# GAT step: routed-FFN weight loads moved into its sync stream, and the per-head neighbour broadcasts rescheduled on the tensor engine

A Trainium2 kernel in raw Bass, reviewed for correctness before it was run.

## The reference

~~~python
import numpy as np
import jax
import jax.numpy as jnp
def _softmax(x, axis=-1):
    return jax.nn.softmax(x, axis=axis)
def _gelu(x):
    return jax.nn.gelu(x, approximate=True)
def _silu(x):
    return jax.nn.silu(x)
def _sigmoid(x):
    return jax.nn.sigmoid(x)
def _layernorm(x, axis=-1, eps=1e-05):
    m = jnp.mean(x, axis=axis, keepdims=True)
    v = jnp.var(x, axis=axis, keepdims=True)
    return (x - m) / jnp.sqrt(v + eps)
def _scatter_add(tgt, idx, src, axis=0):
    return tgt.at[idx].add(src)
def _segment_sum(src, seg, n):
    return jax.ops.segment_sum(src, seg, n)
kernel_name = 'mk_xattn_ffn_d2_seqx_r4_2618ff'
def setup_inputs(seed: int=0):
    np.random.seed(seed)
    _w = jnp.asarray
    def _rec_inputs():
        import jax
        import jax.numpy as jnp
        _rk = jax.random.key(seed)
        x = 0.01048 + 0.1018 * jax.random.normal(jax.random.fold_in(_rk, 1), (4, 512, 512), jnp.float32)
        _lenS = 512 - jax.random.randint(jax.random.fold_in(_rk, 7), (4,), 0, max(1, 512 // 4) + 1, jnp.int32)
        _lenS2 = 512 - jax.random.randint(jax.random.fold_in(_rk, 8), (4,), 0, max(1, 512 // 4) + 1, jnp.int32)
        _ctx_512P = jax.random.normal(jax.random.fold_in(_rk, 11), (4, 16, 128), jnp.float32)
        _ctx_512c = jax.random.dirichlet(jax.random.fold_in(_rk, 511), 0.3 * jnp.ones((16,), jnp.float32), (4, 512))
        _ctx_512t = jnp.einsum('bsk,bkd->bsd', _ctx_512c, _ctx_512P)
        _ctx_512t = _ctx_512t * jax.lax.rsqrt(jnp.mean(jnp.square(_ctx_512t)) + 1e-12) * 0.953939
        ctx_512 = -0.000292821 + 1.00034 * (_ctx_512t + 0.3 * jax.random.normal(jax.random.fold_in(_rk, 611), (4, 512, 128), jnp.float32))
        return (x, ctx_512)
    x, ctx_512 = _rec_inputs()
    def _L0_xattn_setup():
        import jax, jax.numpy as jnp
        import numpy as np
        LRELU_ALPHA = 0.2
        MASK_VAL = -10000000000.0
        B, N, F_IN = (4, 512, 128)
        H, F_OUT = (8, 64)
        F_HID = H * F_OUT
        def gat_layer(x, adj, W, a_self, a_neigh, b):
            feat = jnp.einsum('nf,hfo->hno', x, W)
            attn_self = jnp.einsum('hno,ho->hn', feat, a_self)
            attn_neigh = jnp.einsum('hno,ho->hn', feat, a_neigh)
            e = attn_self[:, :, None] + attn_neigh[:, None, :]
            e = jax.nn.leaky_relu(e, LRELU_ALPHA)
            e = e + MASK_VAL * (1.0 - adj)[None, :, :]
            alpha = jax.nn.softmax(e, axis=-1)
            out = jnp.einsum('hnm,hmo->hno', alpha, feat) + b[:, None, :]
            out = jnp.transpose(out, (1, 0, 2)).reshape(out.shape[1], -1)
            return jax.nn.elu(out)
        key = jax.random.key(seed)
        ks = jax.random.split(key, 10)
        feats = jax.random.normal(ks[0], (B, N, F_IN), dtype=jnp.float32)
        a = (jax.random.uniform(ks[1], (B, N, N)) < 0.01).astype(jnp.float32)
        adj = jnp.maximum(a, jnp.eye(N, dtype=jnp.float32)[None])
        s0 = 1.0 / np.sqrt(F_IN)
        s1 = 1.0 / np.sqrt(F_HID)
        return {'feats': feats, 'adj': adj, 'W0': jax.random.normal(ks[2], (H, F_IN, F_OUT), dtype=jnp.float32) * s0, 'a_self0': jax.random.normal(ks[3], (H, F_OUT), dtype=jnp.float32) * 0.1, 'a_neigh0': jax.random.normal(ks[4], (H, F_OUT), dtype=jnp.float32) * 0.1, 'b0': jnp.zeros((H, F_OUT), dtype=jnp.float32), 'W1': jax.random.normal(ks[5], (H, F_HID, F_OUT), dtype=jnp.float32) * s1, 'a_self1': jax.random.normal(ks[6], (H, F_OUT), dtype=jnp.float32) * 0.1, 'a_neigh1': jax.random.normal(ks[7], (H, F_OUT), dtype=jnp.float32) * 0.1, 'b1': jnp.zeros((H, F_OUT), dtype=jnp.float32)}
    _L0_xattn_all = _L0_xattn_setup()
    _L0_xattn_in = {k: v for k, v in _L0_xattn_all.items() if k in ('W0', 'a_self0', 'a_neigh0', 'b0', 'W1', 'a_self1', 'a_neigh1', 'b1')}
    del _L0_xattn_all
    def _L0_ffn_setup():
        import jax, jax.numpy as jnp
        import numpy as np
        B, S, D = (4, 1024, 512)
        DFF = 4 * D
        SKIP = 0.125
        key = jax.random.key(seed)
        ks = jax.random.split(key, 4)
        s_in = 1.0 / np.sqrt(D).astype(np.float32)
        s_ff = 1.0 / np.sqrt(DFF).astype(np.float32)
        return {'x': jax.random.normal(ks[0], (B, S, D), jnp.float32), 'Wr': jax.random.normal(ks[1], (D, 1), jnp.float32) * s_in, 'br': jnp.zeros((1,), jnp.float32), 'W1': jax.random.normal(ks[2], (D, DFF), jnp.float32) * s_in, 'b1': jnp.zeros((DFF,), jnp.float32), 'W2': jax.random.normal(ks[3], (DFF, D), jnp.float32) * s_ff, 'b2': jnp.zeros((D,), jnp.float32)}
    _L0_ffn_all = _L0_ffn_setup()
    _L0_ffn_in = {k: v for k, v in _L0_ffn_all.items() if k in ('Wr', 'br', 'W1', 'b1', 'W2', 'b2')}
    del _L0_ffn_all
    def _L1_xattn_setup():
        import jax, jax.numpy as jnp
        import numpy as np
        B, S, L = (2, 256, 256)
        DIM_Q, H, K, D_C, D_CQ, R = (512, 16, 128, 128, 384, 64)
        def _rope_tables(seq_len, dim, dtype):
            inv_freq = 1.0 / 10000.0 ** (jnp.arange(0, dim, 2, dtype=dtype) / dim)
            t = jnp.arange(seq_len, dtype=dtype)
            freqs = t[:, None] * inv_freq[None, :]
            sin = jnp.repeat(jnp.sin(freqs), 2, axis=-1)
            cos = jnp.repeat(jnp.cos(freqs), 2, axis=-1)
            return (sin, cos)
        def _rotate_half(x):
            h = x.shape[-1] // 2
            return jnp.concatenate([-x[..., h:], x[..., :h]], axis=-1)
        key = jax.random.key(seed)
        ks = jax.random.split(key, 8)
        s_in = 1.0 / np.sqrt(DIM_Q)
        s_k = 1.0 / np.sqrt(K)
        s_cq = 1.0 / np.sqrt(D_CQ)
        s_c = 1.0 / np.sqrt(D_C)
        return {'hidden_q': jax.random.normal(ks[0], (B, S, DIM_Q), jnp.float32), 'kv_c': jax.random.normal(ks[1], (B, L, D_C), jnp.float32), 'Wq': jax.random.normal(ks[2], (H * K, DIM_Q), jnp.float32) * s_in, 'w_kc_q': jax.random.normal(ks[3], (H, K, D_CQ), jnp.float32) * s_k, 'w_kc_kv': jax.random.normal(ks[4], (H, K, D_C), jnp.float32) * s_k, 'W_qr': jax.random.normal(ks[5], (H, D_CQ, R), jnp.float32) * s_cq / np.sqrt(R), 'W_kr': jax.random.normal(ks[6], (H, D_C, R), jnp.float32) * s_c, 'Wo': jax.random.normal(ks[7], (DIM_Q, H * K), jnp.float32) * s_k}
    _L1_xattn_all = _L1_xattn_setup()
    _L1_xattn_in = {k: v for k, v in _L1_xattn_all.items() if k in ('Wq', 'w_kc_q', 'w_kc_kv', 'W_qr', 'W_kr', 'Wo')}
    del _L1_xattn_all
    def _L1_ffn_setup():
        import jax, jax.numpy as jnp
        import numpy as np
        HIDDEN = 512
        INTER = 2048
        SCALE = 64.0
        def fwht(x):
            orig_shape = x.shape
            n = orig_shape[-1]
            x = x.reshape(-1, n)
            h = 1
            while h < n:
                x = x.reshape(-1, n // (2 * h), 2, h)
                a, b = (x[:, :, 0, :], x[:, :, 1, :])
                x = jnp.stack([a + b, a - b], axis=2).reshape(-1, n)
                h *= 2
            return (x / jnp.sqrt(jnp.asarray(n, x.dtype))).reshape(orig_shape)
        key = jax.random.key(seed)
        ks = jax.random.split(key, 8)
        inp = jax.random.normal(ks[0], (4, 512, HIDDEN), dtype=jnp.float32)
        SU_ug = jnp.where(jax.random.bernoulli(ks[1], 0.5, (HIDDEN,)), 1.0, -1.0).astype(jnp.float32)
        SU_dp = jnp.where(jax.random.bernoulli(ks[2], 0.5, (INTER,)), 1.0, -1.0).astype(jnp.float32)
        Wscale_ug = jax.random.uniform(ks[3], (2 * INTER,), jnp.float32, 0.5, 1.5)
        Wscale_dp = jax.random.uniform(ks[4], (HIDDEN,), jnp.float32, 0.5, 1.5)
        W_up = jax.random.normal(ks[5], (INTER, HIDDEN), dtype=jnp.float32) * 0.02
        W_gate = jax.random.normal(ks[6], (INTER, HIDDEN), dtype=jnp.float32) * 0.02
        W_down = jax.random.normal(ks[7], (HIDDEN, INTER), dtype=jnp.float32) * 0.02
        return {'input': inp, 'SU_ug': SU_ug, 'SU_dp': SU_dp, 'Wscale_ug': Wscale_ug, 'Wscale_dp': Wscale_dp, 'W_up': W_up, 'W_gate': W_gate, 'W_down': W_down}
    _L1_ffn_all = _L1_ffn_setup()
    _L1_ffn_in = {k: v for k, v in _L1_ffn_all.items() if k in ('SU_ug', 'SU_dp', 'Wscale_ug', 'Wscale_dp', 'W_up', 'W_gate', 'W_down')}
    del _L1_ffn_all
    return {'x': x, 'ctx_512': ctx_512, 'L0_xattn_W0': _L0_xattn_in['W0'], 'L0_xattn_a_self0': _L0_xattn_in['a_self0'], 'L0_xattn_a_neigh0': _L0_xattn_in['a_neigh0'], 'L0_xattn_b0': _L0_xattn_in['b0'], 'L0_xattn_W1': _L0_xattn_in['W1'], 'L0_xattn_a_self1': _L0_xattn_in['a_self1'], 'L0_xattn_a_neigh1': _L0_xattn_in['a_neigh1'], 'L0_xattn_b1': _L0_xattn_in['b1'], 'L0_ffn_Wr': _L0_ffn_in['Wr'], 'L0_ffn_br': _L0_ffn_in['br'], 'L0_ffn_W1': _L0_ffn_in['W1'], 'L0_ffn_b1': _L0_ffn_in['b1'], 'L0_ffn_W2': _L0_ffn_in['W2'], 'L0_ffn_b2': _L0_ffn_in['b2'], 'L1_xattn_Wq': _L1_xattn_in['Wq'], 'L1_xattn_w_kc_q': _L1_xattn_in['w_kc_q'], 'L1_xattn_w_kc_kv': _L1_xattn_in['w_kc_kv'], 'L1_xattn_W_qr': _L1_xattn_in['W_qr'], 'L1_xattn_W_kr': _L1_xattn_in['W_kr'], 'L1_xattn_Wo': _L1_xattn_in['Wo'], 'L1_ffn_SU_ug': _L1_ffn_in['SU_ug'], 'L1_ffn_SU_dp': _L1_ffn_in['SU_dp'], 'L1_ffn_Wscale_ug': _L1_ffn_in['Wscale_ug'], 'L1_ffn_Wscale_dp': _L1_ffn_in['Wscale_dp'], 'L1_ffn_W_up': _L1_ffn_in['W_up'], 'L1_ffn_W_gate': _L1_ffn_in['W_gate'], 'L1_ffn_W_down': _L1_ffn_in['W_down']}
def reference(x, ctx_512, L0_xattn_W0, L0_xattn_a_self0, L0_xattn_a_neigh0, L0_xattn_b0, L0_xattn_W1, L0_xattn_a_self1, L0_xattn_a_neigh1, L0_xattn_b1, L0_ffn_Wr, L0_ffn_br, L0_ffn_W1, L0_ffn_b1, L0_ffn_W2, L0_ffn_b2, L1_xattn_Wq, L1_xattn_w_kc_q, L1_xattn_w_kc_kv, L1_xattn_W_qr, L1_xattn_W_kr, L1_xattn_Wo, L1_ffn_SU_ug, L1_ffn_SU_dp, L1_ffn_Wscale_ug, L1_ffn_Wscale_dp, L1_ffn_W_up, L1_ffn_W_gate, L1_ffn_W_down):
    import jax
    import jax.numpy as jnp
    def _L0_xattn_ref(feats, adj, W0, a_self0, a_neigh0, b0, W1, a_self1, a_neigh1, b1):
        import jax, jax.numpy as jnp
        import numpy as np
        LRELU_ALPHA = 0.2
        MASK_VAL = -10000000000.0
        B, N, F_IN = (4, 512, 128)
        H, F_OUT = (8, 64)
        F_HID = H * F_OUT
        def gat_layer(x, adj, W, a_self, a_neigh, b):
            feat = jnp.einsum('nf,hfo->hno', x, W)
            attn_self = jnp.einsum('hno,ho->hn', feat, a_self)
            attn_neigh = jnp.einsum('hno,ho->hn', feat, a_neigh)
            e = attn_self[:, :, None] + attn_neigh[:, None, :]
            e = jax.nn.leaky_relu(e, LRELU_ALPHA)
            e = e + MASK_VAL * (1.0 - adj)[None, :, :]
            alpha = jax.nn.softmax(e, axis=-1)
            out = jnp.einsum('hnm,hmo->hno', alpha, feat) + b[:, None, :]
            out = jnp.transpose(out, (1, 0, 2)).reshape(out.shape[1], -1)
            return jax.nn.elu(out)
        def per_graph(x, a):
            h = gat_layer(x, a, W0, a_self0, a_neigh0, b0)
            return gat_layer(h, a, W1, a_self1, a_neigh1, b1)
        return jax.vmap(per_graph)(feats, adj)
    def _L0_ffn_ref(x, Wr, br, W1, b1, W2, b2):
        import jax, jax.numpy as jnp
        import numpy as np
        B, S, D = (4, 1024, 512)
        DFF = 4 * D
        SKIP = 0.125
        Bs, Ss, Ds = x.shape
        k = max(int(Ss * SKIP), 1)
        logits = (x @ Wr + br)[..., 0]
        weights, idx = jax.lax.top_k(logits, k)
        perm = jnp.argsort(idx, axis=1)
        tokens = jnp.take_along_axis(idx, perm, axis=1)
        fx = jnp.take_along_axis(x, tokens[..., None], axis=1)
        h = jax.nn.gelu(fx @ W1 + b1, approximate=False)
        out_l = h @ W2 + b2
        tw = jax.nn.softmax(weights, axis=1)
        rw = jnp.take_along_axis(tw, perm, axis=1)
        xw = rw[..., None] * out_l
        bidx = jnp.arange(Bs)[:, None]
        return x.at[bidx, tokens].add(xw)
    def _L1_xattn_ref(hidden_q, kv_c, Wq, w_kc_q, w_kc_kv, W_qr, W_kr, Wo):
        import jax, jax.numpy as jnp
        import numpy as np
        B, S, L = (2, 256, 256)
        DIM_Q, H, K, D_C, D_CQ, R = (512, 16, 128, 128, 384, 64)
        def _rope_tables(seq_len, dim, dtype):
            inv_freq = 1.0 / 10000.0 ** (jnp.arange(0, dim, 2, dtype=dtype) / dim)
            t = jnp.arange(seq_len, dtype=dtype)
            freqs = t[:, None] * inv_freq[None, :]
            sin = jnp.repeat(jnp.sin(freqs), 2, axis=-1)
            cos = jnp.repeat(jnp.cos(freqs), 2, axis=-1)
            return (sin, cos)
        def _rotate_half(x):
            h = x.shape[-1] // 2
            return jnp.concatenate([-x[..., h:], x[..., :h]], axis=-1)
        b, s, _ = hidden_q.shape
        l = kv_c.shape[1]
        q_hk = (hidden_q @ Wq.T).reshape(b, s, H, K)
        q_big = jnp.einsum('bshk,hkq->bshq', q_hk, w_kc_q)
        sin, cos = _rope_tables(l, D_C, kv_c.dtype)
        kv_rope = kv_c * cos[None] + _rotate_half(kv_c) * sin[None]
        q_r = jnp.einsum('bshq,hqr->bhsr', q_big, W_qr)
        k_r = jnp.einsum('bld,hdr->bhlr', kv_rope, W_kr)
        scores = jnp.einsum('bhsr,bhlr->bhsl', q_r, k_r)
        attn = jax.nn.softmax(scores, axis=-1)
        ctx_c = jnp.einsum('bhsl,bld->bhsd', attn, kv_rope)
        ctx_lat = jnp.einsum('bhsd,hkd->bshk', ctx_c, w_kc_kv)
        out = ctx_lat.reshape(b, s, H * K) @ Wo.T
        return out
    def _L1_ffn_ref(input, SU_ug, SU_dp, Wscale_ug, Wscale_dp, W_up, W_gate, W_down):
        import jax, jax.numpy as jnp
        import numpy as np
        HIDDEN = 512
        INTER = 2048
        SCALE = 64.0
        def fwht(x):
            orig_shape = x.shape
            n = orig_shape[-1]
            x = x.reshape(-1, n)
            h = 1
            while h < n:
                x = x.reshape(-1, n // (2 * h), 2, h)
                a, b = (x[:, :, 0, :], x[:, :, 1, :])
                x = jnp.stack([a + b, a - b], axis=2).reshape(-1, n)
                h *= 2
            return (x / jnp.sqrt(jnp.asarray(n, x.dtype))).reshape(orig_shape)
        n = SU_ug.shape[0]
        x = input.reshape(-1, n)
        x = fwht(x * SU_ug) / SCALE
        x_up = x @ W_up.T * (Wscale_ug[:INTER] * SCALE)
        x_gate = x @ W_gate.T * (Wscale_ug[INTER:] * SCALE)
        x = jax.nn.silu(x_gate) * x_up
        x = fwht(x * SU_dp) / SCALE
        x = x @ W_down.T * (Wscale_dp * SCALE)
        return x.reshape(input.shape)
    x = x + _L0_xattn_ref(ctx_512, _layernorm(x, axis=-1), L0_xattn_W0, L0_xattn_a_self0, L0_xattn_a_neigh0, L0_xattn_b0, L0_xattn_W1, L0_xattn_a_self1, L0_xattn_a_neigh1, L0_xattn_b1)
    x = x + _L0_ffn_ref(_layernorm(x, axis=-1), L0_ffn_Wr, L0_ffn_br, L0_ffn_W1, L0_ffn_b1, L0_ffn_W2, L0_ffn_b2)
    x = x + _L1_xattn_ref(_layernorm(x, axis=-1), ctx_512, L1_xattn_Wq, L1_xattn_w_kc_q, L1_xattn_w_kc_kv, L1_xattn_W_qr, L1_xattn_W_kr, L1_xattn_Wo)
    x = x + _L1_ffn_ref(_layernorm(x, axis=-1), L1_ffn_SU_ug, L1_ffn_SU_dp, L1_ffn_Wscale_ug, L1_ffn_Wscale_dp, L1_ffn_W_up, L1_ffn_W_gate, L1_ffn_W_down)
    return x
_drawn_inputs = setup_inputs
def setup_inputs(seed=0):
    import zlib
    import numpy as np
    out = dict(_drawn_inputs(seed))
    spreads = {'L0_xattn_b0': (0.0, 0.1),
     'L0_xattn_b1': (0.0, 0.1),
     'L0_ffn_b1': (0.0, 0.8),
     'L0_ffn_b2': (0.0, 0.8)}
    factors = {'L0_ffn_Wr': 8.0,
     'L0_ffn_W1': 8.0,
     'L0_ffn_W2': 8.0,
     'L1_ffn_Wscale_ug': 2.689,
     'L1_ffn_Wscale_dp': 3.946}
    for name, (base, spread) in spreads.items():
        noise = np.random.default_rng([zlib.crc32(name.encode()), seed]).standard_normal(out[name].shape)
        drawn = base * np.exp(spread * noise) if base else spread * noise
        out[name] = jnp.asarray(drawn.astype(out[name].dtype))
    for name, factor in factors.items():
        out[name] = (out[name] * factor).astype(out[name].dtype)
    return out
~~~

## The kernel before

This version passed the check below.

Parts that the change does not touch are left out, as marked.

~~~python
from contextlib import ExitStack
import concourse.bass as bass
from concourse import mybir
ALU = mybir.AluOpType
ACT = mybir.ActivationFunctionType
AX = mybir.AxisListType
F32 = mybir.dt.float32
P = 128
B, N, D = 4, 512, 512
NT = N // P
T = B * NT
KD = D // P
F_IN = 128
GH, GO = 8, 64
GP = GH // 2
TOPK = N // 8
DFF = 4 * D
KF = DFF // P
XH, XR = 16, 64
DCQ = 384
LN_EPS = 1e-5
MASK_VAL = -1.0e10
SLOPE = 0.2
BIG = 3.0e38
def layernorm_stats(dve, act, x_res, stats, mean_var, std, rstd, sems):
    stats_done, var_done, std_done, rstd_done = sems
    def on_vector(before=lambda t: None):
        for t in range(T):
            before(t)
            dve.bn_stats(stats[:, t, :], x_res[:, t, :]).then_inc(stats_done, 1)
        dve.wait_ge(stats_done, T)
        for t in range(T):
            dve.bn_aggr(mean_var[:, t, :], stats[:, t, :]).then_inc(stats_done, 1)
        dve.wait_ge(stats_done, 2 * T)
        dve.tensor_scalar(std[:, :], mean_var[:, :, 1], LN_EPS, None, ALU.add).then_inc(var_done, 1)
        dve.wait_ge(std_done, 1)
        dve.reciprocal(rstd[:, :], std[:, :]).then_inc(rstd_done, 1)
        dve.wait_ge(rstd_done, 1)
    def on_scalar():
        act.wait_ge(var_done, 1)
        act.activation(std[:, :], std[:, :], ACT.Sqrt).then_inc(std_done, 1)
    return on_vector, on_scalar
def gat_step(nc, sem, d, x_res, ident, ident_ready):
    with ExitStack() as ctx:
        sb = lambda name, shape: ctx.enter_context(nc.sbuf_tensor(name, shape, F32))
        ps = lambda name, shape: ctx.enter_context(nc.psum_tensor(name, shape, F32))
        stats, mean_var = sb("g_stats", [P, T, 6]), sb("g_mean_var", [P, T, 2])
        std, rstd = sb("g_std", [P, T]), sb("g_rstd", [P, T])
        weights = [sb("g_w0", [P, 1, GH * GO]), sb("g_w1", [P, KD, GH * GO])]
        vectors = [sb("g_v0", [P, 1, 2 * GH]), sb("g_v1", [P, KD, 2 * GH])]
        a_rows = sb("g_a_rows", [P, 4, GH * GO])
        bias = sb("g_bias", [P, 2, GP])
        product = sb("g_product", [P, GH * GO])
        ctx_in = sb("g_ctx_in", [P, B, N])
        ctx_t = sb("g_ctx_t", [P, 1, N])
        hidden_t = sb("g_hidden_t", [P, GP, N])
        last_t = sb("g_last_t", [P, GP, N])
        mask = sb("g_mask", [P, NT, N])
        row_min, mask_max = sb("g_row_min", [P, NT]), sb("g_mask_max", [P, NT])
        feat = sb("g_feat", [P, NT, GH * GO])
        self_neigh = sb("g_self_neigh", [P, NT, 2 * GH])
        self_part = sb("g_self_part", [P, NT, GH])
        neigh_row = sb("g_neigh_row", [P, 2, N])
        NA, NE = 4, 5
        base = sb("g_base", [P, NA, N])
        expo = sb("g_expo", [P, NE, N])
        neg_max, sums, rsums = sb("g_neg_max", [P, 8]), sb("g_sums", [P, 8]), sb("g_rsums", [P, 8])
        probs_t = sb("g_probs_t", [P, 2, NT, N])
        low, high = sb("g_low", [P, N]), sb("g_high", [P, N])
        neigh_ps = [ps(f"g_neigh_ps{i}", [P, N]) for i in range(2)]
        relu_ps = [ps(f"g_relu_ps{i}", [P, N]) for i in range(2)]
        turn_ps = [ps(f"g_turn_ps{i}", [P, N]) for i in range(2)]
        out_ps = [ps(f"g_out_ps{i}", [P, N]) for i in range(2)]
        x_loaded, w_loaded = sem("g_x_loaded"), sem("g_w_loaded")
        ctx_loaded, ctx_ready = sem("g_ctx_loaded"), sem("g_ctx_ready")
        ln_sems = [sem("g_stats_done"), sem("g_var_done"), sem("g_std_done"), sem("g_rstd_done")]
        product_done, vectors_ready = sem("g_product_done"), sem("g_vectors_ready")
        mask_step, parts_ready = sem("g_mask_step"), sem("g_parts_ready")
        neigh_filled, row_ready, base_ready = sem("g_neigh_filled"), sem("g_row_ready"), sem("g_base_ready")
        relu_ready, expo_ready, exp_done = sem("g_relu_ready"), sem("g_expo_ready"), sem("g_exp_done")
        rsum_ready, probs_ready = sem("g_rsum_ready"), sem("g_probs_ready")
        turned, turn_free = sem("g_turned"), sem("g_turn_free")
        attn_done, out_free = sem("g_attn_done"), sem("g_out_free")
        low_ready, low_exp, hidden_ready = sem("g_low_ready"), sem("g_low_exp"), sem("g_hidden_ready")
        high_ready = sem("g_high_ready")
        row_store = sem("g_row_store")
        TILES = GH * NT
        L_USES = 1 + NT + TILES
        USES = 2 * L_USES + NT
        assert USES % 2 == 0
        LAG = 4
        def use_of(layer, k):
            return layer * L_USES + k
        block = ctx.enter_context(nc.Block())
        @block.sync
        def _(sp):
            for b in range(B):
                sp.dma_start(x_res[:, b * NT:(b + 1) * NT, :],
                             d["x"][b].rearrange("(t p) c -> p t c", p=P)).then_inc(x_loaded, 16)
                sp.dma_start(ctx_in[:, b, :], d["ctx_t"][b]).then_inc(ctx_loaded, 16)
        @block.gpsimd
        def _(pool):
            pool.sem_inc(base_ready, 8)
            with pool.Fori(0, B) as b:
                for layer in range(2):
                    for h in range(GH):
                        for t in range(NT):
                            j = (layer * GH + h) * NT + t
                            pool.wait_ge(row_ready, b * 2 * GH + layer * GH + h + 1)
                            pool.wait_ge(expo_ready, b * 2 * TILES + j + 1)
                            pool.tensor_tensor(base[:, j % NA, :], mask[:, t, :], neigh_row[:, h % 2, :],
                                               ALU.add).then_inc(base_ready, 1)
        @block.tensor
        def _(pe):
            pe.sem_inc(attn_done, 2)
            pe.wait_ge(ident_ready, 16)
            pe.wait_ge(vectors_ready, 2 + 2 * KD)
            with pe.Fori(0, B) as b:
                def turn(u, pieces, source_ready=None):
                    pe.wait_ge(turn_free, b * USES + u + 1)
                    if source_ready:
                        pe.wait_ge(*source_ready)
                    for c, piece in enumerate(pieces):
                        last = pe.transpose(turn_ps[u % 2][:, c * P:(c + 1) * P], piece, ident[:, :])
                    last.then_inc(turned, 1)
                for layer in range(2):
                    source = [ctx_t, hidden_t][layer]
                    chunks = [1, KD][layer]
                    if layer == 0:
                        pe.wait_ge(ctx_ready, b + 1)
                    else:
                        pe.wait_ge(hidden_ready, b * 2 * GP + GP)
                    u = use_of(layer, 0)
                    pe.wait_ge(turn_free, b * USES + u + 1)
                    for t in range(NT):
                        for c in range(chunks):
                            last = pe.matmul(turn_ps[u % 2][:, t * 2 * GH:(t + 1) * 2 * GH],
                                             source[:, c, t * P:(t + 1) * P], vectors[layer][:, c, :],
                                             start=(c == 0), stop=(c == chunks - 1))
                    last.then_inc(turned, 1)
                    def feature(t):
                        u = use_of(layer, 1 + t)
                        pe.wait_ge(turn_free, b * USES + u + 1)
                        for c in range(chunks):
                            last = pe.matmul(turn_ps[u % 2][:, :], source[:, c, t * P:(t + 1) * P],
                                             weights[layer][:, c, :], start=(c == 0), stop=(c == chunks - 1))
                        last.then_inc(turned, 1)
                    def neighbour(h):
                        g = layer * GH + h
                        if h == 0:
                            pe.wait_ge(turn_free, b * USES + use_of(layer, 0) + 1 + 2)
                        pe.wait_ge(relu_ready, b * 2 * TILES + 4 * g + 4)
                        for t in range(NT):
                            last = pe.transpose(neigh_ps[g % 2][:, t * P:(t + 1) * P],
                                                self_neigh[:, t, GH + h:GH + h + 1].to_broadcast([P, P]),
                                                ident[:, :])
                        last.then_inc(neigh_filled, 1)
                    def attend(h, ks):
                        g = layer * GH + h
                        q = layer * GP + h // 2
                        if ks[0] == 0:
                            pe.wait_ge(turn_free, b * USES + use_of(layer, 1 + NT + h * NT + NT - 1) + 1 + 2)
                            if h % 2 == 0:
                                pe.wait_ge(out_free, b * 2 * GP + q + 1)
                        half = (h % 2) * GO
                        for k in ks:
                            last = pe.matmul(out_ps[q % 2][half:half + GO, :], feat[:, k, h * GO:(h + 1) * GO],
                                             probs_t[:, g % 2, k, :], start=(k == 0), stop=(k == NT - 1))
                        if ks[-1] == NT - 1:
                            last.then_inc(attn_done, 1)
                    neighbour(0)
                    feature(0)
                    neighbour(1)
                    for t in range(1, NT):
                        feature(t)
                    for h in range(GH):
                        if 0 < h < GH - 1:
                            neighbour(h + 1)
                        for t in range(NT):
                            j = layer * TILES + h * NT + t
                            turn(use_of(layer, 1 + NT + h * NT + t),
                                 [expo[:, j % NE, c * P:(c + 1) * P] for c in range(NT)],
                                 (probs_ready, b * 2 * TILES + j + 1))
                            if h and t == 2:
                                attend(h - 1, [0, 1])
                            if h and t == 3:
                                attend(h - 1, [2, 3])
                    attend(GH - 1, [0, 1, 2, 3])
                pe.wait_ge(hidden_ready, b * 2 * GP + 2 * GP)
                for t in range(NT):
                    turn(use_of(2, t), [last_t[:, c, t * P:(t + 1) * P] for c in range(GP)])
        @block.scalar
        def _(act):
            act.sem_inc(relu_ready, 8)
            for i, name in enumerate(("a_self0", "a_neigh0", "a_self1", "a_neigh1")):
                act.dma_start(a_rows[:, i, :], d[name].rearrange("h o -> (h o)").partition_broadcast(P)
                              ).then_inc(w_loaded, 16)
            act.dma_start(weights[0][:, 0, :], d["W0"]).then_inc(w_loaded, 16)
            act.dma_start(weights[1][:, :, :], d["W1"]).then_inc(w_loaded, 16)
            for i, name in enumerate(("b0", "b1")):
                act.dma_start(bias[:, i, :], d[name]).then_inc(w_loaded, 16)
            layernorm_stats(None, act, x_res, stats, mean_var, std, rstd, ln_sems)[1]()
            with act.Fori(0, B) as b:
                for layer in range(2):
                    def elu_exp(q):
                        act.wait_ge(low_ready, b * 2 * GP + layer * GP + q + 1)
                        act.activation(low[:, :], low[:, :], ACT.Exp).then_inc(low_exp, 1)
                    def neighbour_row(h):
                        g = layer * GH + h
                        act.wait_ge(neigh_filled, b * 2 * GH + g + 1)
                        act.wait_ge(base_ready, b * 2 * TILES + 4 * g + 4)
                        act.activation(neigh_row[:, g % 2, :], neigh_ps[g % 2][:, :], ACT.Copy, scale=SLOPE
                                       ).then_inc(row_ready, 1)
                    neighbour_row(0)
                    for i in range(TILES + 1):
                        if i < TILES:
                            h, t = i // NT, i % NT
                            g = layer * GH + h
                            j = layer * TILES + i
                            if i == 0:
                                act.wait_ge(parts_ready, b * 2 + layer + 1)
                            act.wait_ge(expo_ready, b * 2 * TILES + j - 2 + 1 + NA)
                            act.activation(relu_ps[j % 2][:, :], neigh_ps[g % 2][:, :], ACT.Relu,
                                           bias=self_part[:, t, h:h + 1], scale=1.0 - SLOPE
                                           ).then_inc(relu_ready, 1)
                        if i:
                            j = layer * TILES + i - 1
                            act.wait_ge(expo_ready, b * 2 * TILES + j + 1 + NA)
                            act.activation(expo[:, j % NE, :], expo[:, j % NE, :], ACT.Exp,
                                           bias=neg_max[:, j % 8:j % 8 + 1], scale=-1.0,
                                           accum_out=sums[:, j % 8:j % 8 + 1]).then_inc(exp_done, 1)
                        if i % NT == 1 and i // NT + 1 < GH:
                            neighbour_row(i // NT + 1)
                        if i in (17, 25):
                            elu_exp((i - 17) // 8)
                    elu_exp(2)
                    elu_exp(3)
        @block.vector
        def _(dve):
            dve.sem_inc(expo_ready, NA)
            dve.sem_inc(turn_free, 2)
            dve.sem_inc(out_free, 2)
            dve.wait_ge(w_loaded, 16 * 8)
            dve.wait_ge(ctx_loaded, 16 * B)
            n_products = 0
# ... lines 246 to 259 left out
            with dve.Fori(0, B) as b:
                M_STEPS = 2 * NT + NT + 1 + NT
# ... lines 262 to 342 left out
def routed_ffn_step(nc, sem, d, x_res, ident, ffn_w1, ffn_w2, ffn_loaded):
    with ExitStack() as ctx:
        sb = lambda name, shape: ctx.enter_context(nc.sbuf_tensor(name, shape, F32))
        ps = lambda name, shape: ctx.enter_context(nc.psum_tensor(name, shape, F32))
        PT = 2 * NT
        KH = DFF // P
        stats, mean_var = sb("r_stats", [P, T, 6]), sb("r_mean_var", [P, T, 2])
        std, rstd = sb("r_std", [P, T]), sb("r_rstd", [P, T])
        wr_row, b2_row = sb("r_wr_row", [P, D]), sb("r_b2_row", [P, D])
        br, b1 = sb("r_br", [P, 1]), sb("r_b1", [P, KH])
        before, not_before = sb("r_before", [P, NT, N]), sb("r_not_before", [P, NT, N])
        slots = sb("r_slots", [P, 2, P])
# ... lines 355 to 384 left out
        LOADS = 8
        block = ctx.enter_context(nc.Block())
        @block.sync
        def _(sp):
            for dst, src in ((wr_row[:, :], d["Wr"].rearrange("d a -> (d a)").partition_broadcast(P)),
                             (b2_row[:, :], d["b2"].partition_broadcast(P)),
                             (br[:, :], d["br"].partition_broadcast(P)), (b1[:, :], d["b1"]),
                             (before[:, :, :], d["before"]), (not_before[:, :, :], d["not_before"]),
                             (slots[:, :, :], d["slots"]), (ones[:, :], d["ones"])):
                sp.dma_start(dst, src).then_inc(loaded, 16)
        @block.gpsimd
        def _(pool):
# ... lines 397 to 403 left out
        def _(pe):
            pe.wait_ge(loaded, 16 * LOADS)
            for pair in range(2):
                pe.wait_ge(logit_ready, pair + 1)
                for g in range(2):
                    if pair:
                        pe.wait_ge(row_copied, 2 * (pair - 1) + g + 1)
                    for t in range(NT):
                        last = pe.transpose(row_ps[g][:, t * P:(t + 1) * P],
                                            logit[:, g * NT + t:g * NT + t + 1].to_broadcast([P, P]), ident[:, :])
                    last.then_inc(row_filled, 1)
                pe.wait_ge(chosen, pair + 1)
# ... lines 416 to 424 left out
                for half in range(2):
                    if pair:
                        pe.wait_ge(turn_copied, 2 * (pair - 1) + half + 1)
                    for i in range(NT):
                        last = pe.transpose(turn_ps[half][:, i * P:(i + 1) * P], onehot[:, half * NT + i, :],
                                            ident[:, :])
                    last.then_inc(turned, 1)
            pe.wait_ge(fx_copied, 2)
            pe.wait_ge(ffn_loaded, 32)
            for f in range(KH):
                if f >= 2:
                    pe.wait_ge(hidden_ready, f - 1)
                for c in range(KD):
                    last = pe.matmul(hidden_ps[f % 2][:, 0:4 * TOPK], ffn_w1[:, c, f * P:(f + 1) * P], fx_t[:, c, :],
                                     start=(c == 0), stop=(c == KD - 1))
                last.then_inc(hidden_filled, 1)
            for r in range(2):
                for f in range(KH):
                    if r == 0:
                        pe.wait_ge(hidden_ready, f + 1)
                    last = pe.matmul(row_ps[r][:, :], hidden_t[:, f, r * P:(r + 1) * P], ffn_w2[:, f, :],
                                     start=(f == 0), stop=(f == KH - 1))
                last.then_inc(out_filled, 1)
# ... lines 448 to 455 left out
        def _(act):
# ... lines 457 to 464 left out
            for f in range(KH):
                act.wait_ge(hidden_filled, f + 1)
                act.activation(hidden_t[:, f, :], hidden_ps[f % 2][:, 0:4 * TOPK], ACT.Gelu, bias=b1[:, f:f + 1]
                               ).then_inc(hidden_ready, 1)
        @block.vector
        def _(dve):
            layernorm_stats(dve, None, x_res, stats, mean_var, std, rstd, ln_sems)[0]()
            dve.wait_ge(loaded, 16 * LOADS)
            for pair in range(2):
# ... lines 474 to 480 left out
                for i in range(PT):
                    n = pair * PT + i
                    dve.wait_ge(y_ready, n + 1)
                    if i == 0 and pair:
                        dve.wait_ge(count_done, 2 * PT * pair)
                    if i >= 2:
# ... lines 487 to 550 left out
def cross_attention_step(nc, sem, d, x_res, ident):
    with ExitStack() as outer:
        keep = lambda name, shape: outer.enter_context(nc.sbuf_tensor(name, shape, F32))
        XP = XH // 2
# ... lines 555 to 559 left out
        with ExitStack() as ctx:
            sb = lambda name, shape: ctx.enter_context(nc.sbuf_tensor(name, shape, F32))
            ps = lambda name, shape: ctx.enter_context(nc.psum_tensor(name, shape, F32))
            KC = DCQ // P
# ... lines 564 to 575 left out
            AP_, QP, OP = 2, KD * 2, XH
            wo_v = d["wo"]
            @block.sync
            def _(sp):
                sp.dma_start(kcq_t[:, :, :, :], d["kcq"]).then_inc(a_loaded, 16)
                sp.dma_start(wqr[:, :, :, :], d["wqr"]).then_inc(a_loaded, 16)
                sp.dma_start(wq[:, :, :], d["wq"]).then_inc(q_loaded, 16)
                for n in range(XH // 2):
                    if n >= 2:
                        sp.wait_ge(filled, AP_ + QP + 2 * n - 2)
                    at = 2 * (n % 2)
                    sp.dma_start(wo_t[:, at:at + 2, :], wo_v[:, 2 * n:2 * n + 2, :]).then_inc(o_loaded[n % 2], 16)
            @block.gpsimd
            def _(pool):
# ... lines 590 to 642 left out
            def _(act):
                ctx_v = d["ctx"].rearrange("b (t p) f -> p (b t) f", p=P)
                H = F_IN // 2
# ... lines 646 to 675 left out
        with ExitStack() as ctx:
            sb = lambda name, shape: ctx.enter_context(nc.sbuf_tensor(name, shape, F32))
            ps = lambda name, shape: ctx.enter_context(nc.psum_tensor(name, shape, F32))
            stats, mean_var = sb("x_stats", [P, T, 6]), sb("x_mean_var", [P, T, 2])
            std, rstd = sb("x_std", [P, T]), sb("x_rstd", [P, T])
            NE = 4
# ... lines 682 to 699 left out
            TILES = XH * NT
            USES = NT + TILES
            PUSES = 2 * XP + NT
            LAG = 3
            block = ctx.enter_context(nc.Block())
            @block.tensor
            def _(pe):
                pe.sem_inc(latent_filled, 2)
                with pe.Fori(0, B) as b:
                    for t in range(NT):
                        pe.wait_ge(turn_free, b * USES + t + 1)
                        pe.wait_ge(y_ready, b * NT + t + 1)
                        for c in range(KD):
                            last = pe.transpose(turn_ps[t % 2][:, c * P:(c + 1) * P], expo[:, t, c * P:(c + 1) * P],
                                                ident[:, :])
                        last.then_inc(turned, 1)
                    for n in range(2 * XP):
# ... lines 717 to 731 left out
                    for i in range(TILES + 2 * NT + 1):
# ... lines 733 to 738 left out
                        if 0 <= i - LAG < TILES:
# ... lines 740 to 742 left out
                            for c in range(NT):
                                last = pe.transpose(turn_ps[n % 2][:, c * P:(c + 1) * P],
                                                    expo[:, n % NE, c * P:(c + 1) * P], ident[:, :])
                            last.then_inc(turned, 1)
                        if i - 2 * NT >= 0 and i - 2 * NT < TILES:
                            h, k = (i - 2 * NT) // NT, i % NT
                            if k == 0:
# ... lines 750 to 764 left out
            def _(act):
# ... lines 766 to 769 left out
                with act.Fori(0, B) as b:
# ... lines 771 to 774 left out
                    for i in range(TILES + LAG + 2):
# ... lines 776 to 781 left out
                        if 0 <= n < TILES:
# ... lines 783 to 786 left out
                            act.activation(probs_t[:, h % 2, :, t * P:(t + 1) * P],
                                           turn_ps[n % 2][:, :].rearrange("p (k n) -> p k n", k=NT), ACT.Copy
                                           ).then_inc(turn_free, 1)
                        if n >= 2 * NT and n % NT == 1 and n // NT - 2 < XH:
                            h = n // NT - 2
                            act.wait_ge(latent_filled, b * XH + h + 1 + 2)
# ... lines 793 to 826 left out
def gated_ffn_step(nc, sem, d, x_res, ident, out):
    with ExitStack() as outer:
        keep = lambda name, shape: outer.enter_context(nc.sbuf_tensor(name, shape, F32))
# ... lines 830 to 834 left out
        down_scale = keep("f_down_scale", [P, D])
        ffn_loaded, small_loaded = sem("f_loaded"), sem("f_small_loaded")
        z_t = keep("f_z_t", [P, KF, N])
        scales_ready = sem("f_scales_ready")
        with ExitStack() as ctx:
            ps = lambda name, shape: ctx.enter_context(nc.psum_tensor(name, shape, F32))
# ... lines 841 to 844 left out
            @block.sync
            def _(sp):
                sp.dma_start(down_w[:, :, :], d["down_t"]).then_inc(down_loaded, 16)
                sp.dma_start(up_w[:, :, :], d["up_t"]).then_inc(ffn_loaded, 16)
                sp.dma_start(gate_w[:, :, :], d["gate_t"]).then_inc(ffn_loaded, 16)
            @block.scalar
            def _(act):
# ... lines 852 to 887 left out
        with ExitStack() as ctx:
            sb = lambda name, shape: ctx.enter_context(nc.sbuf_tensor(name, shape, F32))
            ps = lambda name, shape: ctx.enter_context(nc.psum_tensor(name, shape, F32))
# ... lines 891 to 904 left out
            USES = 2 * KD
            block = ctx.enter_context(nc.Block())
            @block.sync
            def _(sp):
                out_v = out.rearrange("b (t p) c -> b p t c", p=P)
                with sp.Fori(0, B) as b:
                    sp.wait_ge(down_free, b * NT + NT + 2)
                    sp.dma_start(out_v[bass.ds(b, 1)].rearrange("a p t c -> (a p) t c"),
                                 x_res[:, bass.ds(b * NT, NT), :]).then_inc(stored, 16)
                sp.wait_ge(stored, 16 * B)
            @block.tensor
            def _(pe):
                pe.wait_ge(ffn_loaded, 32)
                with pe.Fori(0, B) as b:
                    pe.wait_ge(y_ready, b * NT + NT)
                    for c in range(KD):
                        pe.wait_ge(turn_free, b * USES + c + 1)
                        for t in range(NT):
                            last = pe.transpose(turn_ps[c % 2][:, t * P:(t + 1) * P], y[:, t, c * P:(c + 1) * P],
                                                ident[:, :])
                        last.then_inc(turned, 1)
                    pe.wait_ge(mix_step, b * 4 + 4)
# ... lines 927 to 952 left out
                        act.wait_ge(turned, b * USES + c + 1)
                        act.activation(y_t[:, c, :], turn_ps[c % 2][:, :], ACT.Copy, scale=su_up[:, c:c + 1]
                                       ).then_inc(turn_free, 1)
                    for c in range(KD):
                        act.wait_ge(turned, b * USES + KD + c + 1)
                        act.activation(mixed_t[:, c, :], turn_ps[c % 2][:, :], ACT.Copy).then_inc(turn_free, 1)
                    for f in range(KF):
                        act.wait_ge(gate_filled, b * KF + f + 1)
                        act.wait_ge(z_ready, b * KF + f + 1)
                        act.activation(silu[:, f % 2, :], gate_ps[f % 2][:, :], ACT.Silu,
                                       scale=gate_scale[:, f:f + 1]).then_inc(silu_ready, 1)
            @block.vector
            def _(dve):
                dve.sem_inc(z_ready, 2)
                dve.sem_inc(down_free, 2)
                layernorm_stats(dve, None, x_res, stats, mean_var, std, rstd, ln_sems)[0]()
                with dve.Fori(0, B) as b:
                    for t in range(NT):
                        dve.tensor_scalar(y[:, t, :], x_res[:, bass.ds(b * NT + t, 1), :].rearrange("p a c -> p (a c)"),
                                          mean_var[:, bass.ds(b * NT + t, 1), 0], rstd[:, bass.ds(b * NT + t, 1)],
                                          ALU.subtract, ALU.mult).then_inc(y_ready, 1)
                    dve.wait_ge(turn_free, b * USES + KD + 2)
                    done = 0
                    for step, source, target in ((1, y_t, mixed_t), (2, mixed_t, y_t)):
                        pairs = lambda m: m[:, :, :].rearrange("p (a two s) n -> p a two (s n)", two=2, s=step)
                        s, t = pairs(source), pairs(target)
                        dve.tensor_tensor(t[:, :, 0], s[:, :, 0], s[:, :, 1], ALU.add).then_inc(mix_step, 1)
                        dve.tensor_tensor(t[:, :, 1], s[:, :, 0], s[:, :, 1], ALU.subtract).then_inc(mix_step, 1)
                        done += 2
                        dve.wait_ge(mix_step, b * 4 + done)
                    for f in range(KF):
                        dve.wait_ge(silu_ready, b * KF + f + 1)
                        dve.scalar_tensor_tensor(z_t[:, f, :], up_ps[f % 2][:, :], up_scale[:, f:f + 1],
                                                 silu[:, f % 2, :], ALU.mult, ALU.mult).then_inc(z_ready, 1)
                    for t in range(NT):
                        dve.wait_ge(down_filled, b * NT + t + 1)
                        x_tile = x_res[:, bass.ds(b * NT + t, 1), :].rearrange("p a c -> p (a c)")
                        dve.tensor_tensor(x_tile, x_tile, down_ps[t % 2][:, :], ALU.add).then_inc(down_free, 1)
def build(nc, a, out):
    with ExitStack() as ctx:
        sem = lambda name: ctx.enter_context(nc.semaphore(name))
        x_res = ctx.enter_context(nc.sbuf_tensor("x_res", [P, T, D], F32))
        ident = ctx.enter_context(nc.sbuf_tensor("ident", [P, P], F32))
        ident_ready = sem("ident_ready")
        with ExitStack() as ffn:
            ffn_w1 = ffn.enter_context(nc.sbuf_tensor("ffn_w1", [P, KD, DFF], F32))
            ffn_w2 = ffn.enter_context(nc.sbuf_tensor("ffn_w2", [P, KF, D], F32))
            ffn_loaded = sem("ffn_loaded")
            with nc.Block() as block:
                @block.sync
                def _(sp):
                    sp.dma_start(ident[:, :], a["ident"]).then_inc(ident_ready, 16)
                @block.scalar
                def _(act):
                    act.dma_start(ffn_w1[:, :, :], a["ffn_w1"]
                                  ).then_inc(ffn_loaded, 16)
                    act.dma_start(ffn_w2[:, :, :], a["ffn_w2"]
                                  ).then_inc(ffn_loaded, 16)
            gat_step(nc, sem, dict(x=a["x"], ctx_t=a["ctx_t"], W0=a["gat_w0"], W1=a["gat_w1"],
                                   a_self0=a["L0_xattn_a_self0"], a_neigh0=a["L0_xattn_a_neigh0"],
                                   a_self1=a["L0_xattn_a_self1"], a_neigh1=a["L0_xattn_a_neigh1"],
                                   b0=a["gat_b0"], b1=a["gat_b1"]), x_res, ident, ident_ready)
            routed_ffn_step(nc, sem, dict(Wr=a["L0_ffn_Wr"], br=a["L0_ffn_br"], b1=a["ffn_b1"], b2=a["L0_ffn_b2"],
                                          before=a["before"], not_before=a["not_before"], slots=a["slots"],
                                          ones=a["ones"]), x_res, ident, ffn_w1, ffn_w2, ffn_loaded)
        cross_attention_step(nc, sem, dict(wq=a["wq"], kcq=a["kcq"], wqr=a["wqr"],
                                           wo=a["wo"], kckv=a["kckv"], wkr=a["wkr"],
                                           ctx=a["ctx_512"], ctx_t=a["ctx_t"], cos=a["cos"], sin=a["sin"],
                                           cos_t=a["cos_t"], sin_t=a["sin_t"]), x_res, ident)
        gated_ffn_step(nc, sem, dict(up_t=a["up_t"], gate_t=a["gate_t"], down_t=a["down_t"],
                                     hadamard=a["hadamard"], su_up=a["su_up"], su_down=a["su_down"],
                                     up_scale=a["up_scale"], gate_scale=a["gate_scale"],
                                     down_scale=a["L1_ffn_Wscale_dp"]), x_res, ident, out)
def laid_out(i):
    def pairs(v):
        return i[v].reshape(GP, 2 * GO).T
    def columns(v):
        return v.reshape(-1, P).T
    def swap(v, *axes):
        return i[v].transpose(axes)
    def chunked(m):
        return m.reshape(-1, P, *m.shape[1:]).swapaxes(0, 1)
    names = ["x", "ctx_512", "L0_xattn_a_self0", "L0_xattn_a_neigh0", "L0_xattn_a_self1", "L0_xattn_a_neigh1",
             "L0_ffn_Wr", "L0_ffn_br", "L0_ffn_b2", "L1_ffn_Wscale_dp"]
    return {**{n: i[n] for n in names}, "ctx_t": swap("ctx_512", 0, 2, 1),
            "gat_w0": swap("L0_xattn_W0", 1, 0, 2).reshape(F_IN, -1),
            "gat_w1": chunked(swap("L0_xattn_W1", 1, 0, 2).reshape(D, -1)),
            "gat_b0": pairs("L0_xattn_b0"), "gat_b1": pairs("L0_xattn_b1"),
            "ffn_w1": chunked(i["L0_ffn_W1"]), "ffn_w2": chunked(i["L0_ffn_W2"]), "ffn_b1": columns(i["L0_ffn_b1"]),
            "kcq": chunked(swap("L1_xattn_w_kc_q", 2, 0, 1)), "wqr": chunked(swap("L1_xattn_W_qr", 1, 0, 2)),
            "wq": chunked(i["L1_xattn_Wq"]), "wo": chunked(swap("L1_xattn_Wo", 1, 0)),
            "kckv": swap("L1_xattn_w_kc_kv", 1, 0, 2), "wkr": swap("L1_xattn_W_kr", 1, 0, 2),
            "up_t": chunked(swap("L1_ffn_W_up", 1, 0)), "gate_t": chunked(swap("L1_ffn_W_gate", 1, 0)),
            "down_t": chunked(swap("L1_ffn_W_down", 1, 0)),
            "su_up": columns(i["L1_ffn_SU_ug"]), "su_down": columns(i["L1_ffn_SU_dp"]),
            "up_scale": columns(i["L1_ffn_Wscale_ug"][:DFF]), "gate_scale": columns(i["L1_ffn_Wscale_ug"][DFF:])}
def constants():
    import numpy as np
    f32 = np.float32
    row, column = np.arange(N).reshape(NT, P).T[:, :, None], np.arange(N)[None, None, :]
    slots = np.full((P, 2, P), -1.0, f32)
    for g in range(2):
        slots[:, g, g * TOPK:(g + 1) * TOPK] = np.arange(TOPK)
    inv_freq = f32(1.0) / f32(10000.0) ** (np.arange(0, F_IN, 2, dtype=f32) / f32(F_IN))
    freqs = np.arange(N, dtype=f32)[:, None] * inv_freq[None, :]
    cos = np.repeat(np.cos(freqs), 2, axis=-1)
    sin = np.repeat(np.sin(freqs), 2, axis=-1)
    sin[:, :F_IN // 2] *= f32(-1.0)
    rows = lambda m: m.reshape(NT, P, F_IN).transpose(1, 0, 2)
    hadamard = np.ones((1, 1), f32)
    while hadamard.shape[0] < P:
        hadamard = np.block([[hadamard, hadamard], [hadamard, -hadamard]])
    return {"cos": np.ascontiguousarray(rows(cos)), "sin": np.ascontiguousarray(rows(sin)),
            "cos_t": np.ascontiguousarray(cos.T), "sin_t": np.ascontiguousarray(sin.T), "hadamard": hadamard,
            "ident": np.eye(P, dtype=f32), "ones": np.ones((P, P), f32), "slots": slots,
            "before": (column < row).astype(f32), "not_before": (column >= row).astype(f32)}
def kernel(**inputs):
# ... lines 1070 to 1075 left out
    a = {name: nc.dram_tensor(f"in_{name}", v.shape, F32, kind="ExternalInput").ap() for name, v in arrays.items()}
    out = nc.dram_tensor("out", (B, N, D), F32, kind="ExternalOutput").ap()
# ... lines 1078 to 1081 left out
~~~

## The change

The two large routed-FFN weight loads leave the opening block and are issued from the sync engine inside the GAT step, after the GAT weights have landed, so that they do not compete with the loads the GAT step needs first. On the tensor engine, the broadcast of the next neighbour row is issued right after the last probability transpose of a head, ahead of the second half of the previous head's attention matmuls. The scalar engine then gets its next neighbour row a little earlier, while the arithmetic stays the same.

~~~diff
--- before.py
+++ after.py
@@ -39,9 +39,9 @@
     def on_scalar():
         act.wait_ge(var_done, 1)
         act.activation(std[:, :], std[:, :], ACT.Sqrt).then_inc(std_done, 1)
     return on_vector, on_scalar
-def gat_step(nc, sem, d, x_res, ident, ident_ready):
+def gat_step(nc, sem, d, x_res, ident, ident_ready, ffn_w1, ffn_w2, ffn_loaded):
     with ExitStack() as ctx:
         sb = lambda name, shape: ctx.enter_context(nc.sbuf_tensor(name, shape, F32))
         ps = lambda name, shape: ctx.enter_context(nc.psum_tensor(name, shape, F32))
         stats, mean_var = sb("g_stats", [P, T, 6]), sb("g_mean_var", [P, T, 2])
@@ -97,8 +97,11 @@
             for b in range(B):
                 sp.dma_start(x_res[:, b * NT:(b + 1) * NT, :],
                              d["x"][b].rearrange("(t p) c -> p t c", p=P)).then_inc(x_loaded, 16)
                 sp.dma_start(ctx_in[:, b, :], d["ctx_t"][b]).then_inc(ctx_loaded, 16)
+            sp.wait_ge(w_loaded, 16 * 8)
+            sp.dma_start(ffn_w1[:, :, :], d["ffn_w1"]).then_inc(ffn_loaded, 16)
+            sp.dma_start(ffn_w2[:, :, :], d["ffn_w2"]).then_inc(ffn_loaded, 16)
         @block.gpsimd
         def _(pool):
             pool.sem_inc(base_ready, 8)
             with pool.Fori(0, B) as b:
@@ -173,17 +176,17 @@
                     neighbour(1)
                     for t in range(1, NT):
                         feature(t)
                     for h in range(GH):
-                        if 0 < h < GH - 1:
-                            neighbour(h + 1)
                         for t in range(NT):
                             j = layer * TILES + h * NT + t
                             turn(use_of(layer, 1 + NT + h * NT + t),
                                  [expo[:, j % NE, c * P:(c + 1) * P] for c in range(NT)],
                                  (probs_ready, b * 2 * TILES + j + 1))
                             if h and t == 2:
                                 attend(h - 1, [0, 1])
+                            if t == 3 and h + 2 < GH:
+                                neighbour(h + 2)
                             if h and t == 3:
                                 attend(h - 1, [2, 3])
                     attend(GH - 1, [0, 1, 2, 3])
                 pe.wait_ge(hidden_ready, b * 2 * GP + 2 * GP)
@@ -1001,18 +1004,13 @@
             with nc.Block() as block:
                 @block.sync
                 def _(sp):
                     sp.dma_start(ident[:, :], a["ident"]).then_inc(ident_ready, 16)
-                @block.scalar
-                def _(act):
-                    act.dma_start(ffn_w1[:, :, :], a["ffn_w1"]
-                                  ).then_inc(ffn_loaded, 16)
-                    act.dma_start(ffn_w2[:, :, :], a["ffn_w2"]
-                                  ).then_inc(ffn_loaded, 16)
             gat_step(nc, sem, dict(x=a["x"], ctx_t=a["ctx_t"], W0=a["gat_w0"], W1=a["gat_w1"],
                                    a_self0=a["L0_xattn_a_self0"], a_neigh0=a["L0_xattn_a_neigh0"],
                                    a_self1=a["L0_xattn_a_self1"], a_neigh1=a["L0_xattn_a_neigh1"],
-                                   b0=a["gat_b0"], b1=a["gat_b1"]), x_res, ident, ident_ready)
+                                   b0=a["gat_b0"], b1=a["gat_b1"], ffn_w1=a["ffn_w1"], ffn_w2=a["ffn_w2"]),
+                     x_res, ident, ident_ready, ffn_w1, ffn_w2, ffn_loaded)
             routed_ffn_step(nc, sem, dict(Wr=a["L0_ffn_Wr"], br=a["L0_ffn_br"], b1=a["ffn_b1"], b2=a["L0_ffn_b2"],
                                           before=a["before"], not_before=a["not_before"], slots=a["slots"],
                                           ones=a["ones"]), x_res, ident, ffn_w1, ffn_w2, ffn_loaded)
         cross_attention_step(nc, sem, dict(wq=a["wq"], kcq=a["kcq"], wqr=a["wqr"],
~~~

## The check

The check is the build for the chip, then a run in the instruction-level simulator with its race detector on. The run must end, and the outputs must be finite and agree with the reference within bounds. The ways it can end:

A. it passes
B. a data race: two accesses to the same memory (SBUF, PSUM or DRAM) that nothing orders, a PSUM bank conflict among them
C. a semaphore race: a wait that different increments can meet, or an increment or clear that is not ordered with a wait and can change what the wait sees
D. deadlock or hang: instructions wait on each other for ever, whether the build finds the cycle, the simulator stops, or the run times out
E. NaN or inf turns up in an output or on the way
F. wrong values: finite, but they differ from the reference by more than the check allows
G. a read of memory that was never written or still holds another tile's data, or an access out of bounds
H. the build refuses the kernel: no space, an operand or instruction that the hardware rules do not allow, or a check of the builder such as low-precision accumulation
I. the chip stops the program with an error

## The review, before the run

**Neighbour order on PE.** The old code ran `neighbour(h + 1)` at the start of heads 1 to 6, which gives rows 2 to 7. The new code runs `neighbour(h + 2)` at `t == 3` of heads 0 to 5, which again gives rows 2 to 7. With `neighbour(0)` and `neighbour(1)` unchanged, `neigh_filled` still rises 8 times per layer and 16 times per trip. That fits the scalar wait `b * 2 * GH + g + 1`.

The actual move is small. Before: `turn(h,3)`, `attend(h-1,[2,3])`, `neighbour(h+2)`. Now the last two are swapped. For `h = 0` there is no attend, so nothing changes.

**Deadlock.** `neighbour(h+2)` waits for `relu_ready >= b*64 + 4*g + 4` with `g = layer*8 + h + 2`. The semaphore starts at 8, so this asks for `4*(g-1)` relus, which is every relu through head `h`. For layer 1, `h = 0`, `g = 10`, the wait is 44, or 36 relus: 32 from layer 0 and 4 from head 0.

The preceding `turn(h,3)` waited on `probs_ready` for tile `4h+3`. That needs the tile's exponent, which ACT issues after its relu. The new wait is therefore already met and cannot depend on the `attn_done` that now comes later. `attend` with `ks[0] == 2` has no wait of its own.

**`neigh_ps[g % 2]`.** PE writes it; ACT reads it in `neighbour_row` and in four relus. Row `g` overwrites row `g-2`. The `relu_ready` wait covers the last relu of `g-2`, and `neighbour_row(g-2)` precedes those relus on ACT. The bank is free.

**Orderings the old sequence gave for free.** `neigh_filled` for `h+2` used to imply that `attend(h-1)` was complete, and now it does not. The visible ACT and Pool consumers touch only `neigh_ps`, `neigh_row`, `relu_ps`, `self_part`, `neg_max`, `mask`, `expo`, `base`, `low` and `sums`, none of which `attend` uses.

`probs_t[g % 2]` is the buffer at risk, and the code that fills it is not shown. Its source, `turn(g,0)`, still follows all of `attend(g-2)` in PE order, so `turned` carries the order. The seed `pe.sem_inc(attn_done, 2)` also suggests an explicit guard. This hidden consumer deserves the least trust.

**PSUM groups.** The transposes now fall inside the open accumulation in `out_ps`, between k = 1 and k = 2. They write a different tensor and bank: 2 neigh + 2 relu + 2 turn + 2 out fill the eight banks. The Trainium skill's PSUM page confines a start flag's clearing to the written bank and quadrants, so the partial sums survive. `turn` was already interleaved in the same way.

**`self_neigh`.** Row 7 is now read earlier. The next layer's overwrite depends on PE work that comes later, so it is safe.

**FFN weight loads.** `sp.wait_ge(w_loaded, 16 * 8)` matches exactly eight ACT loads: four attention rows, two weights and two biases. Nothing on ACT ahead of those loads waits on sync. Because 128 is the full total, no subset of increments can meet it.

`ffn_loaded` still receives 2 × 16, and `pe.wait_ge(ffn_loaded, 32)` still precedes the first use of `ffn_w1`. `ffn_w2` is read later by the same engine.

**Storage.** `ffn_w1` and `ffn_w2` are allocated in `build` before `gat_step` is entered and live through `routed_ffn_step`. They are disjoint from the GAT buffers, and the SBUF footprint is unchanged. PE consumes both before they are released.

**Build.** The shapes and source layouts of the two loads are the same, both are plain fp32 copies, and only the issuing engine differs. `d` gains `ffn_w1` and `ffn_w2`, and the new `gat_step` parameters match the call. The opening block keeps only the sync load of `ident`, still guarded by `ident_ready`. The `x` and `ctx_t` loads precede the new ones on sync, so their counts are unaffected.

**Numerics.** No operand, accumulation order within a group, or constant changes.

Chances: A 94%, B 2%, C 1%, D 1%, E 0.3%, F 0.7%, G 0.4%, H 0.4%, I 0.2%.

Forecast: A

## The result

The version passed the check.

## Which parts matter

Each of these was run through the same check:

- the change without its part at lines 101 to 101 (from `@block.gpsimd`) of the kernel before: deadlocked ("DeadlockException: Deadlock detected! / simulate(): machine quiescent with 54 timeline(s) still parked — deadlock: /   core 0 I-3341: parked on DeviceAcquire { device: Engine { engine: PE, component: WAIT_STAGE }, role: OTHER, parts: DeviceParts { mask: 65535, mode: 0 } }")
- the change without its part at lines 1005 to 1010 (from `@block.scalar`) of the kernel before: passed the check

## Why

The change has two parts: PE runs the same work in a slightly different order, and two loads move to another engine.

**Row count.** The old loop called `neighbour(h + 1)` for heads 1 to 6. The new one calls `neighbour(h + 2)` for heads 0 to 5, under `if t == 3 and h + 2 < GH`. Both give rows 2 to 7, so `neigh_filled` still rises 8 times per layer and 16 per trip, as ACT's `b * 2 * GH + g + 1` expects. Dropping `h + 2 < GH` would have asked for rows 8 and 9. Their column `GH + h` would lie past the 16 columns of `self_neigh`, and the count would drift (not run).

**Reuse of `neigh_ps[g % 2]`.** Row `g` overwrites row `g - 2`. The wait `relu_ready >= b * 2 * TILES + 4 * g + 4`, with a seed of 8, asks for `4 * (g - 1)` relus, which is all of them through row `g - 2`. ACT runs `neighbour_row(g - 2)` before those relus, so both readers of the bank are done. A threshold lowered by four would no longer cover the relus of row `g - 2` by itself; the order would then rest on the `probs_ready` waits of the turns before it (not run).

**No new cycle.** In PE order, `turn(h, 3)` comes first, then `neighbour(h + 2)`, then the second half of `attend(h - 1)`. The new wait needs relus through tile `4h + 3`. On ACT that tile's relu precedes its exponent. `turn(h, 3)` already waited on `probs_ready` for the tile, so the wait should be met on arrival and cannot depend on the later attend. The producer of `probs_ready` is in lines left out; the full run ended.

**Open accumulation.** Four transposes now fall between k = 1 and k = 2 of a group in `out_ps`. The eight PSUM tensors each fill 2 KiB per partition, one bank each. The Trainium skill's PSUM page confines the clearing of written bits to the written bank and quadrants, so the partial sums stay.

**`probs_t[g % 2]`.** The second half of `attend(g - 2)` still stands before `turn(g, 0)` in PE order. Refilling that buffer for head `g` needs the output of that turn, so it should follow it; the lines that refill it are left out.

**FFN loads.** In code order, `pe.wait_ge(ffn_loaded, 32)` in `routed_ffn_step` comes after the sync loads in `gat_step`. With the three added sync lines left out, and the old ACT loads also gone, nothing in the printed code increments the `ffn_loaded` made in `build` (`gated_ffn_step` makes another semaphore under that variable name). That run deadlocked, with an instruction parked on PE's `WAIT_STAGE`. The message names no semaphore, so tying it to this wait is an inference from the code, though a strong one. The gate `sp.wait_ge(w_loaded, 16 * 8)` equals the full total of eight ACT loads, and nothing ahead of those loads waits on sync.

**Keeping both sets of loads.** With the old ACT loads left in, the check still passed. Their removal is therefore not needed for the check. `ffn_loaded` then has four increments of 16 against a wait for 32. Why no race was reported there is not settled by the lines shown.

**Not settled.** No run isolates the PE reorder, and nothing shown measures whether either part saves time.

## On a chip

The simulator pass gives no timing, so whether the delayed FFN loads arrive in time to be hidden, or the earlier neighbour rows help, is open; nothing shown measures either. The Trainium skill's PSUM page says a collision on one bank and quadrant raises an error on the chip, so the safety of `neigh_ps` there rests on the waits in the code, `relu_ready` and `neigh_filled` among them.

## The review in hindsight

The review was right. The deciding step was to compare the old and new PE sequences and find the move to be a swap of `neighbour(h+2)` with the second half of `attend(h-1)`. It then worked the `relu_ready` threshold out with numbers, for example 44 with a seed of 8 giving 36 relus at layer 1, head 0. With the order of ACT's reads that closed the bank reuse, and with the `probs_ready` wait of `turn(h,3)` the deadlock.

It also paired the removed ACT loads with the added sync loads: "`ffn_loaded` still receives 2 × 16". The run without the sync lines supports the importance of that pairing, since it deadlocked.

Its least-trusted place, the hidden filler of `probs_t`, was argued from PE order and not from the filler itself. The lines that fill the buffer are left out, so that was as far as the text allowed. No real flaw stands out.

## What to carry to other kernels

When a load is moved between engines, check that its semaphore still receives exactly the total its consumer waits for: removing the old issue without adding the new one deadlocked here. A duplicate issue passed the same check, so a pass alone does not show that the counts are tidy. When PE work with a start flag of its own is moved inside an open accumulation group, check that it writes another bank or quadrant and that its own wait cannot depend on PE work that now comes later.
